# A change to a kernel

A Trainium2 kernel in Tile for eight cores. Each change is traced through the code before it is run; then its result is given, and at the end why.

## The inputs

From the reference program:

~~~python
kernel_name = 'mk_audio_tower_d1_tok_audfeat512_r4_ba0586'
~~~

The reference program's inputs, by name, type and shape, before any split over the cores:

~~~text
x: bfloat16 [16, 8008, 1]
L0_tok_W: bfloat16 [128, 64]
L0_tok_pos_embed: bfloat16 [1, 250, 128]
L0_attn_A: bfloat16 [2, 128, 16]
L0_attn_D_skip: bfloat16 [2, 128]
L0_attn_WB: bfloat16 [2, 128, 16]
L0_attn_bB: bfloat16 [2, 16]
L0_attn_WC: bfloat16 [2, 128, 16]
L0_attn_bC: bfloat16 [2, 16]
L0_attn_Wdt: bfloat16 [2, 128, 128]
L0_attn_bdt: bfloat16 [2, 128]
L0_attn_Wlin: bfloat16 [2, 128, 128]
L0_attn_blin: bfloat16 [2, 128]
L0_attn_Wdec: bfloat16 [128, 128]
L0_attn_bdec: bfloat16 [128]
L0_ffn_Wr: bfloat16 [128, 8]
L0_ffn_br: bfloat16 [8]
L0_ffn_W1: bfloat16 [8, 128, 512]
L0_ffn_b1: bfloat16 [8, 512]
L0_ffn_W2: bfloat16 [8, 512, 128]
L0_ffn_b2: bfloat16 [8, 128]
~~~

## The kernel

This version passes the check below.

~~~python
from concourse import mybir, bass
from concourse.masks import make_identity
from concourse.mybir import AluOpType as ALU, ActivationFunctionType as ACT
BF = mybir.dt.bfloat16
HF = mybir.dt.float16
F32 = mybir.dt.float32
L = 249
P = 125
LP = 2 * P
D, N, E, FF = 128, 16, 8, 512
NG = 16
XL = 8008
def input_shard_spec():
    return {"x": (("core_a", "core_b", "hbm"), None, None)}
def kernel(tc, ins, outs):
    nc = tc.nc
    out = outs[0]
    V, S, G, T = nc.vector, nc.scalar, nc.gpsimd, nc.tensor
    x, pos = ins["x"], ins["L0_tok_pos_embed"]
    def dram(t, offset, ap):
        a = t[tuple(slice(None) for _ in t.shape)]
        return bass.AP(a.tensor, offset, ap)
    with tc.sbuf_pool(name="const", bufs=1) as cp, tc.sbuf_pool(name="work", bufs=1) as wp, \
            tc.psum_pool(name="ps", bufs=1) as pp:
        def ct(shape, dt, name):
            return cp.tile(shape, dt, name=name)
        bufs_of = {"A": 2, "E": 2, "O": 1, "G": 1, "H": 1, "X": 1}
        def bank(shape, tag, name):
            return pp.tile(shape, F32, name=name, tag=tag, bufs=bufs_of[tag])
        S.preload_act_table_set("natural_log_exp_and_others")
        xr = ct([P, 2, 2, 64], BF, "xr")
        post = ct([P, 2, D], BF, "post")
        wtok = ct([D, 64], BF, "wtok")
        ident = ct([128, 128], BF, "ident")
        make_identity(nc, ident[:])
        wdt = ct([D, 2, D], BF, "wdt")
        wlin = ct([D, 2, D], BF, "wlin")
        wb = ct([D, 2, N], BF, "wb")
        wc = ct([D, 2, N], BF, "wc")
        at = ct([D, 2, N], BF, "at")
        wdec = ct([D, D], BF, "wdec")
        vr = ct([10, 128], BF, "vr")
        w1 = ct([D, E, FF], BF, "w1")
        w2 = ct([128, E, 4, D], BF, "w2")
        b1r = ct([E, FF], BF, "b1r")
        b2r = ct([E, D], BF, "b2r")
        wr = ct([D, E], BF, "wr")
        brr = ct([1, E], BF, "brr")
        bdr = ct([1, D], BF, "bdr")
        Q = nc.sync
        Q.dma_start(out=xr[:, 0, :, :], in_=dram(x, 0, [[64, P], [32, 2], [1, 64]]))
        S.dma_start(out=wtok[:], in_=ins["L0_tok_W"][:, :])
        Q.dma_start(out=xr[:P - 1, 1, :, :], in_=dram(x, XL, [[64, P - 1], [32, 2], [1, 64]]))
        Q.dma_start(out=xr[P - 1:P, 1, :, :], in_=dram(x, XL + 248 * 32, [[64, 1], [0, 2], [1, 64]]))
        S.dma_start(out=post[:P - 1, :, :], in_=pos[0, 0:248, :].rearrange("(p q) d -> p q d", q=2))
        S.dma_start(out=post[P - 1:P, :, :], in_=dram(pos, 248 * D, [[D, 1], [0, 2], [1, D]]))
        Q.dma_start(out=at[:], in_=ins["L0_attn_A"].rearrange("i k e -> k i e"))
        S.dma_start(out=wdt[:], in_=ins["L0_attn_Wdt"].rearrange("i k e -> k i e"))
        Q.dma_start(out=vr[2:4, :], in_=ins["L0_attn_bdt"][:, :])
        Q.dma_start(out=vr[0:2, :], in_=ins["L0_attn_D_skip"][:, :])
        Q.dma_start(out=vr[4:6, :], in_=ins["L0_attn_blin"][:, :])
        S.dma_start(out=vr[6:8, :].rearrange("p (j n) -> p j n", n=N), in_=dram(ins["L0_attn_bB"], 0, [[N, 2], [0, 8], [1, N]]))
        S.dma_start(out=vr[8:10, :].rearrange("p (j n) -> p j n", n=N), in_=dram(ins["L0_attn_bC"], 0, [[N, 2], [0, 8], [1, N]]))
        Q.dma_start(out=wb[:], in_=ins["L0_attn_WB"].rearrange("i k e -> k i e"))
        Q.dma_start(out=wc[:], in_=ins["L0_attn_WC"].rearrange("i k e -> k i e"))
        Q.dma_start(out=wlin[:], in_=ins["L0_attn_Wlin"].rearrange("i k e -> k i e"))
        Q.dma_start(out=wdec[:], in_=ins["L0_attn_Wdec"][:, :])
        Q.dma_start(out=bdr[:], in_=dram(ins["L0_attn_bdec"], 0, [[D, 1], [1, D]]))
        Q.dma_start(out=b1r[:], in_=ins["L0_ffn_b1"][:, :])
        Q.dma_start(out=b2r[:], in_=ins["L0_ffn_b2"][:, :])
        Q.dma_start(out=wr[:], in_=ins["L0_ffn_Wr"][:, :])
        Q.dma_start(out=brr[:], in_=dram(ins["L0_ffn_br"], 0, [[E, 1], [1, E]]))
        for e in range(0, E, 2):
            Q.dma_start(out=w1[:, e:e + 2, :], in_=ins["L0_ffn_W1"][e:e + 2].rearrange("e d f -> d e f"))
            Q.dma_start(out=w2[:, e:e + 2, :, :], in_=ins["L0_ffn_W2"][e:e + 2].rearrange("e (p c) d -> p e c d", c=4))
        ones = ct([1, 128], BF, "ones")
        V.memset(ones[:], 1.0)
        epst = ct([128, 1], F32, "epst")
        V.memset(epst[:], 1e-5)
        c30 = ct([128, 1], F32, "c30")
        V.memset(c30[:], 30.0)
        s0 = ct([128, 128, N], BF, "s0")
        V.tensor_copy(s0[:], ident[:].unsqueeze(2).to_broadcast([128, 128, N]))
        z = ct([128, 248], BF, "z")
        G.memset(z[:], 0.0)
        G.memset(z[:, 120:128], 1.0)
        G.affine_select(out=z[:, 120:128], in_=z[:, 120:128], compare_op=ALU.is_ge, fill=0.0, base=0,
                        pattern=[[-16, 8]], channel_multiplier=1)
        G.affine_select(out=z[:, 120:128], in_=z[:, 120:128], compare_op=ALU.is_ge, fill=0.0, base=15,
                        pattern=[[16, 8]], channel_multiplier=-1)
        NA = 3
        a_t = [ct([128, 4, L], F32, f"a{k}") for k in range(NA)]
        for k in range(NA):
            G.memset(a_t[k][:, :, 0:1], 0.0)
        yb = [[ct([128, LP], HF, f"yb{i}{b}") for b in range(2)] for i in range(2)]
        rb = [[ct([128, LP], HF, f"rb{i}{b}") for b in range(2)] for i in range(2)]
        for i in range(2):
            for b in range(2):
                G.memset(rb[i][b][:, L:], 0.0)
        sela = ct([128, 2, 128, N], BF, "sela")
        V.tensor_tensor(sela[:, 0], s0[:], at[:, 0].unsqueeze(1).to_broadcast([128, 128, N]), ALU.mult)
        G.tensor_tensor(sela[:, 1], s0[:], at[:, 1].unsqueeze(1).to_broadcast([128, 128, N]), ALU.mult)
        wbrep = ct([D, 2, 8, N], BF, "wbrep")
        wcrep = ct([D, 2, 8, N], BF, "wcrep")
        for i in range(2):
            G.tensor_copy(wbrep[:, i], wb[:, i].unsqueeze(1).to_broadcast([D, 8, N]))
            G.tensor_copy(wcrep[:, i], wc[:, i].unsqueeze(1).to_broadcast([D, 8, N]))
        cols = ct([128, 10], F32, "cols")
        nbdt = ct([128, 2], F32, "nbdt")
        dgd = ct([128, 2, 128], BF, "dgd")
        b1c = ct([128, 4, E], F32, "b1c")
        wf = ct([D, D], HF, "wf")
        brow = ct([1, D], HF, "brow")
        blb = ct([128, 1], BF, "blb")
        wlt = ct([D, D], BF, "wlt")
        wt = ct([64, D], BF, "wt")
        xt = ct([64, 2, 2, P], BF, "xt")
        def layernorm(h, xn, n, tag):
            st = wp.tile([P, n, 6], F32, name="st" + tag)
            mv = wp.tile([P, n, 2], F32, name="mv" + tag)
            ln = wp.tile([P, n], F32, name="ln" + tag)
            rs = wp.tile([P, n], F32, name="rs" + tag)
            for q in range(n):
                V.bn_stats(st[:, q, :], h[:, q, :])
            for q in range(n):
                V.bn_aggr(mv[:, q, :], st[:, q, :])
            S.activation(ln[:], mv[:, :, 1], ACT.Ln, bias=epst[:P, 0:1])
            S.activation(rs[:], ln[:], ACT.Exp, scale=-0.5)
            for q in range(n):
                V.tensor_scalar(xn[:, q, :], h[:, q, :], mv[:, q, 0:1], rs[:, q:q + 1], ALU.subtract, ALU.mult)
        def tok(h, b, first, close):
            for q in range(2):
                T.matmul(h[:, q, :], lhsT=xt[:, b, q, :], rhs=wt[:], start=(first and q == 0), stop=False, skip_group_check=True)
            T.matmul(h.rearrange("p q d -> p (q d)"), lhsT=ident[:P, :P], rhs=post[:].rearrange("p q d -> p (q d)"),
                     start=False, stop=close, skip_group_check=True)
        def untokens(ps, xn, first, last):
            v = ps.rearrange("d (p q) -> d q p", q=2)
            for q in range(2):
                T.matmul(v[:, q, :], lhsT=xn[:, q, :], rhs=ident[:P, :P], start=(first and q == 0), stop=(last and q == 1), skip_group_check=True)
        xn = wp.tile([P, 4, D], HF, name="xn")
        pw = bank([64, D], "G", "pw")
        T.matmul(pw[:], lhsT=wtok[:], rhs=ident[:], start=True, stop=True)
        S.copy(wt[:], pw[:])
        px = bank([64, 4, P], "A", "px")
        for k in range(4):
            T.matmul(px[:, k, :], lhsT=xr[:, k // 2, k % 2, :], rhs=ident[:P, :P], start=(k == 0), stop=(k == 3), skip_group_check=True)
        V.tensor_copy(xt[:].rearrange("k b q p -> k (b q) p"), px[:])
        h1 = bank([P, 4, D], "H", "h1")
        tok(h1[:, 0:2, :], 0, True, False)
        tok(h1[:, 2:4, :], 1, False, True)
        layernorm(h1, xn, 4, "0")
        py = bank([128, 2, LP], "X", "py")
        for b in range(2):
            untokens(py[:, b, :], xn[:, 2 * b:2 * b + 2, :], b == 0, b == 1)
        S.copy(yb[0][0][:], py[:, 0, :])
        S.copy(yb[0][1][:], py[:, 1, :])
        pv = bank([128, 10], "O", "pv")
        T.matmul(pv[:], lhsT=vr[:], rhs=ident[:10, :10], start=True, stop=True)
        V.tensor_copy(cols[:], pv[:])
        V.tensor_scalar(nbdt[:], cols[:, 2:4], -1.0, 30.0, ALU.mult, ALU.add)
        for i in range(2):
            G.tensor_scalar(dgd[:, i, :], ident[:], cols[:, i:i + 1], None, ALU.mult)
        st_ = {}
        def prologue(i, b):
            y = yb[i][b]
            if i == 1:
                pl = bank([128, 512], "G", "pl")
                T.matmul(pl[:, :LP], lhsT=wlin[:, 0, :], rhs=rb[0][b][:], start=True, stop=True)
                S.activation(y[:], pl[:, :LP], ACT.Identity, bias=cols[:, 4:5])
            yv = y[:, 0:L]
            pd = bank([128, 512], "G", "pd")
            T.matmul(pd[:, :L], lhsT=wdt[:, i, :], rhs=yv, start=True, stop=True)
            def t(name, dt):
                return wp.tile([128, L], dt, name=name, tag=name, bufs=2)
            rr, ee, ll = t("rr", F32), t("ee", F32), t("ll", F32)
            dt, u, bb, cb = t("dt", HF), t("u", HF), t("bb", HF), t("cb", HF)
            S.activation(rr[:], pd[:, :L], ACT.Relu, bias=nbdt[:, i:i + 1], scale=-1.0)
            S.activation(ee[:], rr[:], ACT.Exp, bias=c30[:, 0:1], scale=-1.0)
            S.activation(ll[:], ee[:], ACT.Ln, bias=1.0)
            V.scalar_tensor_tensor(dt[:], pd[:, :L], cols[:, 2 + i:3 + i], ll[:], ALU.add, ALU.max)
            V.tensor_tensor(u[:], dt[:], yv, ALU.mult)
            for wrep, dst, k in ((wbrep, bb, 6), (wcrep, cb, 8)):
                pbc = bank([128, 512], "G", "pbc")
                T.matmul(pbc[:, :L], lhsT=wrep[:, i].rearrange("k j n -> k (j n)"), rhs=yv, start=True, stop=True)
                S.activation(dst[:], pbc[:, :L], ACT.Identity, bias=cols[:, k + i:k + i + 1])
            st_[i, b] = (dt, u, bb, cb, yv)
        cnt = [0]
        def scan(i, b, steps):
            dt, u, bb, cb, yv = st_[i, b]
            for g0, ng in steps:
                if g0 == 0:
                    po = bank([128, 512], "O", "po")
                    st_["po", i, b] = po
                    T.matmul(po[:, :L], lhsT=dgd[:, i, :], rhs=yv, start=True, stop=False, skip_group_check=True)
                po = st_["po", i, b]
                a = a_t[cnt[0] % NA]
                cnt[0] += 1
                ue = wp.tile([128, 4, L], HF, name="ue", tag="ue", bufs=3)
                for k in range(0, ng, 2):
                    pa = bank([128, 512], "A", "pa")
                    pu = bank([128, 512], "E", "pu")
                    for m in range(2):
                        g = g0 + k + m
                        T.matmul(pa[:, m * L:m * L + L], lhsT=sela[:, i, g * 8:g * 8 + 8, :].rearrange("d j n -> d (j n)"), rhs=dt[:], start=(m == 0), stop=(m == 1), skip_group_check=True)
                    for m in range(2):
                        g = g0 + k + m
                        T.matmul(pu[:, m * L:m * L + L], lhsT=s0[:, g * 8:g * 8 + 8, :].rearrange("d j n -> d (j n)"), rhs=u[:], start=(m == 0), stop=(m == 1), skip_group_check=True)
                    S.activation(a[:, k:k + 2, 1:], pa[:, :2 * L].rearrange("p (g l) -> p g l", g=2)[:, :, 1:], ACT.Exp)
                    S.copy(ue[:, k:k + 2, :], pu[:, :2 * L].rearrange("p (g l) -> p g l", g=2))
                bt = wp.tile([128, 4, L], HF, name="bt", tag="bt", bufs=3)
                V.tensor_tensor(bt[:, :ng, :], ue[:, :ng, :], bb[:].unsqueeze(1).to_broadcast([128, ng, L]), ALU.mult)
                ht = wp.tile([128, 4, L], HF, name="ht", tag="ht", bufs=3)
                V.tensor_tensor_scan(ht[:, :ng, :].rearrange("p g c -> p (g c)"), a[:, :ng, :].rearrange("p g l -> p (g l)"),
                                     bt[:, :ng, :].rearrange("p g c -> p (g c)"), 0.0, ALU.mult, ALU.add)
                hc = wp.tile([128, 4, L], HF, name="hc", tag="hc", bufs=3)
                for k in range(0, ng, 2):
                    G.tensor_tensor(hc[:, k:k + 2, :], ht[:, k:k + 2, :], cb[:].unsqueeze(1).to_broadcast([128, 2, L]), ALU.mult)
                    for m in range(2):
                        g = g0 + k + m
                        T.matmul(po[:, :L], lhsT=z[:, 120 - 8 * g:248 - 8 * g], rhs=hc[:, k + m, :], start=False, stop=(g == NG - 1), skip_group_check=True)
        def epilogue(i, b):
            S.activation(rb[i][b][:, :L], st_["po", i, b][:, :L], ACT.Relu)
        def moe_head(b):
            h2 = bank([P, 2, D], "H", "h2")
            tok(h2[:], b, True, False)
            rv = rb[1][b][:].rearrange("d (p q) -> d q p", q=2)
            for q in range(2):
                T.matmul(h2[:, q, :], lhsT=ones[:, :P], rhs=brow[:], start=False, stop=False, skip_group_check=True)
                T.matmul(h2[:, q, :], lhsT=ones[:, :P], rhs=bdr[:], start=False, stop=False, skip_group_check=True)
                T.matmul(h2[:, q, :], lhsT=rv[:, q, :], rhs=wf[:], start=False, stop=(q == 1), skip_group_check=True)
            xn2 = wp.tile([P, 2, D], HF, name=f"xn2{b}")
            layernorm(h2, xn2, 2, f"m{b}")
            pq = bank([128, 512], "G", "pq")
            untokens(pq[:, :LP], xn2[:], True, True)
            xm = wp.tile([128, LP], HF, name=f"xm{b}")
            S.copy(xm[:], pq[:, :LP])
            xv = xm[:].rearrange("d (p q) -> d q p", q=2)
            pr = bank([P, 2, E], "G", "pr")
            for q in range(2):
                T.matmul(pr[:, q, :], lhsT=xv[:, q, :], rhs=wr[:], start=(q == 0), stop=False, skip_group_check=True)
                T.matmul(pr[:, q, :], lhsT=ones[:, :P], rhs=brr[:], start=False, stop=(q == 1), skip_group_check=True)
            def t(shape, name, dt=F32):
                return wp.tile(shape, dt, name=f"{name}{b}")
            lg, mx, ex, mk = t([P, 2, E], "lg"), t([P, 2, 8], "mx"), t([P, 2, E], "ex"), t([P, 2, E], "mk")
            sm, cw, cwb = t([P, 2], "sm"), t([P, 2, E], "cw"), t([P, 2, E], "cwb", HF)
            V.tensor_copy(lg[:], pr[:])
            for q in range(2):
                V.max(mx[:, q, :], lg[:, q, :])
            V.tensor_tensor(ex[:], lg[:], mx[:, :, 0:1].to_broadcast([P, 2, E]), ALU.subtract)
            S.activation(ex[:], ex[:], ACT.Exp)
            V.tensor_tensor(mk[:], lg[:], mx[:, :, 1:2].to_broadcast([P, 2, E]), ALU.is_ge)
            V.reduce_sum(sm[:], ex[:], axis=mybir.AxisListType.X)
            V.reciprocal(sm[:], sm[:])
            V.tensor_tensor(mk[:], mk[:], sm[:].unsqueeze(2).to_broadcast([P, 2, E]), ALU.mult)
            V.tensor_tensor(cw[:], ex[:], mk[:], ALU.mult)
            V.tensor_copy(cwb[:], cw[:])
            pc = bank([E, 2, P], "G", "pc")
            cwt = t([E, 2, P], "cwt", HF)
            for q in range(2):
                T.matmul(pc[:, q, :], lhsT=cwb[:, q, :], rhs=ident[:P, :P], start=(q == 0), stop=(q == 1), skip_group_check=True)
            V.tensor_copy(cwt[:], pc[:])
            for q in range(2):
                T.matmul(h2[:, q, :], lhsT=cwt[:, q, :], rhs=b2r[:], start=False, stop=(q == 1), skip_group_check=True)
            acc = t([P, 2, D], "acc")
            S.copy(acc[:], h2[:])
            st_["m", b] = (xm, cw, acc, t([P, 2, D], "mine", BF))
        def moe(b, es, tags, xtags, dve):
            xm, cw, acc, mine = st_["m", b]
            for e in es:
                w1v = w1[:, e, :].rearrange("d (p c) -> d c p", c=4)
                pe = bank([P, 2, D], xtags[e % len(xtags)], "pe")
                for c in range(4):
                    k = e * 4 + c
                    ph = bank([128, 512], tags[k % len(tags)], "ph")
                    T.matmul(ph[:, :LP], lhsT=w1v[:, c, :], rhs=xm[:], start=True, stop=True)
                    hh = wp.tile([128, LP], HF, name="hh", tag="hh", bufs=4)
                    if k % 3 in dve:
                        V.tensor_scalar(hh[:], ph[:, :LP], b1c[:, c, e:e + 1], 0.0, ALU.add, ALU.max)
                    else:
                        S.activation(hh[:], ph[:, :LP], ACT.Relu, bias=b1c[:, c, e:e + 1])
                    hv = hh[:].rearrange("f (p q) -> f q p", q=2)
                    for q in range(2):
                        T.matmul(pe[:, q, :], lhsT=hv[:, q, :], rhs=w2[:, e, c, :], start=(c == 0 and q == 0), stop=(c == 3 and q == 1), skip_group_check=True)
                for q in range(2):
                    dst = mine if e == E - 1 else acc
                    V.scalar_tensor_tensor(dst[:, q, :], pe[:, q, :], cw[:, q, e:e + 1], acc[:, q, :], ALU.mult, ALU.add)
        every = [ct([P, 8, 2, D], BF, f"every{b}") for b in range(2)]
        def gather(b):
            mine = st_["m", b][3]
            with tc.collective(replica_groups=[list(range(8))], shared_outs=[every[b][:]], sems=1) as cc:
                (recv,) = cc.sems
                cc.remote_dma_broadcast_einops(every[b][:].rearrange("p r q d -> p r (q d)"), mine[:].rearrange("p q d -> p (q d)"), remote_sem=recv, repeat="R p f -> S p R f")
                cc.wait_inc(recv, 16, acquire=[every[b][:]])
            ob = out.rearrange("(r b) l d -> b r l d", b=2)[b]
            Q.dma_start(out=ob[:, 0:248, :].rearrange("r (p q) d -> p r (q d)", q=2),
                        in_=every[b][:P - 1].rearrange("p r q d -> p r (q d)"))
            S.dma_start(out=ob[:, 248:249, :].rearrange("r l d -> l r d"), in_=every[b][P - 1:P, :, 0, :])
        full = [(0, 4), (4, 4), (8, 4), (12, 4)]
        prologue(0, 0)
        scan(0, 0, [(0, 2), (2, 2)])
        prologue(0, 1)
        scan(0, 0, full[1:])
        V.tensor_copy(blb[:], cols[:, 5:6])
        pwl = bank([D, D], "G", "pwl")
        T.matmul(pwl[:], lhsT=wlin[:, 1, :], rhs=ident[:], start=True, stop=True)
        S.copy(wlt[:], pwl[:])
        pwf = bank([D, D], "G", "pwf")
        T.matmul(pwf[:], lhsT=wlt[:], rhs=wdec[:], start=True, stop=True)
        S.copy(wf[:], pwf[:])
        pb = bank([1, D], "G", "pb")
        T.matmul(pb[:], lhsT=blb[:], rhs=wdec[:], start=True, stop=True)
        S.copy(brow[:], pb[:])
        pb1 = bank([128, 4 * E], "G", "pb1")
        for c in range(4):
            T.matmul(pb1[:, c * E:(c + 1) * E], lhsT=b1r[:].rearrange("e (p c) -> e c p", c=4)[:, c, :], rhs=ident[:E, :E],
                     start=(c == 0), stop=(c == 3), skip_group_check=True)
        S.copy(b1c[:].rearrange("p c e -> p (c e)"), pb1[:])
        scan(0, 1, full[:1])
        epilogue(0, 0)
        prologue(1, 0)
        scan(0, 1, full[1:])
        scan(1, 0, full[:1])
        epilogue(0, 1)
        prologue(1, 1)
        scan(1, 0, full[1:])
        scan(1, 1, full[:1])
        epilogue(1, 0)
        moe_head(0)
        scan(1, 1, full[1:2])
        moe(0, range(0, 2), "E", "X", ())
        scan(1, 1, full[2:3])
        moe(0, range(2, 4), "E", "X", ())
        scan(1, 1, [(12, 2), (14, 2)])
        epilogue(1, 1)
        moe_head(1)
        moe(0, range(4, 8), "EA", "XO", (2,))
        gather(0)
        moe(1, range(0, 8), "EA", "XO", (2,))
        gather(1)
~~~

## The check

Each version is built for the chip and then run in the instruction-level simulator with its race detector on. The run must end, and the outputs must be finite and agree with the reference within bounds. A version can fail by a data race, a semaphore race, a deadlock, NaN or inf, wrong values, a read of memory that it has not written, or a refusal by the build. The simulator fills memory that was never written with NaN and refuses most reads of bytes that still belong to an earlier tile. Tile gives a tile its slot at its first write; tiles of one tag take their slots in the order in which the code first writes them, while other ready work may be reordered; a deadlock over slots is found when the kernel is built.

## Change 1, to the kernel above

~~~diff
--- before.py
+++ after.py
@@ -21,7 +21,7 @@
         a = t[tuple(slice(None) for _ in t.shape)]
         return bass.AP(a.tensor, offset, ap)
     with tc.sbuf_pool(name="const", bufs=1) as cp, tc.sbuf_pool(name="work", bufs=1) as wp, \
-            tc.psum_pool(name="ps", bufs=1) as pp:
+            tc.psum_pool(name="ps", bufs=1) as pp, tc.tile_pool(name="dr", bufs=1, space=bass.MemoryType.DRAM) as dp:
         def ct(shape, dt, name):
             return cp.tile(shape, dt, name=name)
         bufs_of = {"A": 2, "E": 2, "O": 1, "G": 1, "H": 1, "X": 1}
@@ -41,46 +41,48 @@
         wdec = ct([D, D], BF, "wdec")
         vr = ct([10, 128], BF, "vr")
         w1 = ct([D, E, FF], BF, "w1")
+        w1z = ct([D, E, FF], BF, "w1z")
+        w1p = ct([D, E, FF], HF, "w1p")
         w2 = ct([128, E, 4, D], BF, "w2")
-        b1r = ct([E, FF], BF, "b1r")
         b2r = ct([E, D], BF, "b2r")
         wr = ct([D, E], BF, "wr")
-        brr = ct([1, E], BF, "brr")
+        wrz = ct([D, E], BF, "wrz")
+        wrp = ct([D, E], HF, "wrp")
         bdr = ct([1, D], BF, "bdr")
         Q = nc.sync
-        Q.dma_start(out=xr[:, 0, :, :], in_=dram(x, 0, [[64, P], [32, 2], [1, 64]]))
+        V.memset(xr[:, :, 1, :], 0.0)
+        Q.dma_start(out=xr[:, :, 0, :], in_=dram(x, 0, [[64, P], [XL, 2], [1, 64]]))
         S.dma_start(out=wtok[:], in_=ins["L0_tok_W"][:, :])
-        Q.dma_start(out=xr[:P - 1, 1, :, :], in_=dram(x, XL, [[64, P - 1], [32, 2], [1, 64]]))
-        Q.dma_start(out=xr[P - 1:P, 1, :, :], in_=dram(x, XL + 248 * 32, [[64, 1], [0, 2], [1, 64]]))
-        S.dma_start(out=post[:P - 1, :, :], in_=pos[0, 0:248, :].rearrange("(p q) d -> p q d", q=2))
-        S.dma_start(out=post[P - 1:P, :, :], in_=dram(pos, 248 * D, [[D, 1], [0, 2], [1, D]]))
+        Q.dma_start(out=xr[:P - 1, :, 1, :], in_=dram(x, 32, [[64, P - 1], [XL, 2], [1, 64]]))
+        S.dma_start(out=post[:], in_=pos[0, :, :].rearrange("(p q) d -> p q d", q=2))
         Q.dma_start(out=at[:], in_=ins["L0_attn_A"].rearrange("i k e -> k i e"))
         S.dma_start(out=wdt[:], in_=ins["L0_attn_Wdt"].rearrange("i k e -> k i e"))
         Q.dma_start(out=vr[2:4, :], in_=ins["L0_attn_bdt"][:, :])
+        S.dma_start(out=wb[:], in_=ins["L0_attn_WB"].rearrange("i k e -> k i e"))
         Q.dma_start(out=vr[0:2, :], in_=ins["L0_attn_D_skip"][:, :])
+        S.dma_start(out=wc[:], in_=ins["L0_attn_WC"].rearrange("i k e -> k i e"))
         Q.dma_start(out=vr[4:6, :], in_=ins["L0_attn_blin"][:, :])
         S.dma_start(out=vr[6:8, :].rearrange("p (j n) -> p j n", n=N), in_=dram(ins["L0_attn_bB"], 0, [[N, 2], [0, 8], [1, N]]))
-        S.dma_start(out=vr[8:10, :].rearrange("p (j n) -> p j n", n=N), in_=dram(ins["L0_attn_bC"], 0, [[N, 2], [0, 8], [1, N]]))
-        Q.dma_start(out=wb[:], in_=ins["L0_attn_WB"].rearrange("i k e -> k i e"))
-        Q.dma_start(out=wc[:], in_=ins["L0_attn_WC"].rearrange("i k e -> k i e"))
-        Q.dma_start(out=wlin[:], in_=ins["L0_attn_Wlin"].rearrange("i k e -> k i e"))
-        Q.dma_start(out=wdec[:], in_=ins["L0_attn_Wdec"][:, :])
-        Q.dma_start(out=bdr[:], in_=dram(ins["L0_attn_bdec"], 0, [[D, 1], [1, D]]))
-        Q.dma_start(out=b1r[:], in_=ins["L0_ffn_b1"][:, :])
-        Q.dma_start(out=b2r[:], in_=ins["L0_ffn_b2"][:, :])
-        Q.dma_start(out=wr[:], in_=ins["L0_ffn_Wr"][:, :])
-        Q.dma_start(out=brr[:], in_=dram(ins["L0_ffn_br"], 0, [[E, 1], [1, E]]))
-        for e in range(0, E, 2):
-            Q.dma_start(out=w1[:, e:e + 2, :], in_=ins["L0_ffn_W1"][e:e + 2].rearrange("e d f -> d e f"))
-            Q.dma_start(out=w2[:, e:e + 2, :, :], in_=ins["L0_ffn_W2"][e:e + 2].rearrange("e (p c) d -> p e c d", c=4))
-        ones = ct([1, 128], BF, "ones")
-        V.memset(ones[:], 1.0)
-        epst = ct([128, 1], F32, "epst")
-        V.memset(epst[:], 1e-5)
-        c30 = ct([128, 1], F32, "c30")
-        V.memset(c30[:], 30.0)
+        Q.dma_start(out=vr[8:10, :].rearrange("p (j n) -> p j n", n=N), in_=dram(ins["L0_attn_bC"], 0, [[N, 2], [0, 8], [1, N]]))
+        def late_loads():
+            Q.dma_start(out=wlin[:], in_=ins["L0_attn_Wlin"].rearrange("i k e -> k i e"))
+            Q.dma_start(out=wdec[:], in_=ins["L0_attn_Wdec"][:, :])
+            Q.dma_start(out=bdr[:], in_=dram(ins["L0_attn_bdec"], 0, [[D, 1], [1, D]]))
+            Q.dma_start(out=b2r[:], in_=ins["L0_ffn_b2"][:, :])
+            Q.dma_start(out=wr[:], in_=ins["L0_ffn_Wr"][:, :])
+            Q.dma_start(out=wrz[:], in_=dram(ins["L0_ffn_Wr"], 0, [[0, D], [1, E]]))
+            for e in range(0, E, 2):
+                Q.dma_start(out=w1[:, e:e + 2, :], in_=ins["L0_ffn_W1"][e:e + 2].rearrange("e d f -> d e f"))
+                Q.dma_start(out=w1z[:, e:e + 2, :], in_=dram(ins["L0_ffn_W1"], e * D * FF, [[0, D], [D * FF, 2], [1, FF]]))
+                Q.dma_start(out=w2[:, e:e + 2, :, :], in_=ins["L0_ffn_W2"][e:e + 2].rearrange("e (p c) d -> p e c d", c=4))
         s0 = ct([128, 128, N], BF, "s0")
         V.tensor_copy(s0[:], ident[:].unsqueeze(2).to_broadcast([128, 128, N]))
+        ones = ct([1, 128], BF, "ones")
+        G.memset(ones[:], 1.0)
+        epst = ct([128, 1], F32, "epst")
+        G.memset(epst[:], 1e-5)
+        c30 = ct([128, 1], F32, "c30")
+        G.memset(c30[:], 30.0)
         z = ct([128, 248], BF, "z")
         G.memset(z[:], 0.0)
         G.memset(z[:, 120:128], 1.0)
@@ -88,34 +90,30 @@
                         pattern=[[-16, 8]], channel_multiplier=1)
         G.affine_select(out=z[:, 120:128], in_=z[:, 120:128], compare_op=ALU.is_ge, fill=0.0, base=15,
                         pattern=[[16, 8]], channel_multiplier=-1)
-        NA = 3
+        NA = 4
         a_t = [ct([128, 4, L], F32, f"a{k}") for k in range(NA)]
         for k in range(NA):
             G.memset(a_t[k][:, :, 0:1], 0.0)
         yb = [[ct([128, LP], HF, f"yb{i}{b}") for b in range(2)] for i in range(2)]
         rb = [[ct([128, LP], HF, f"rb{i}{b}") for b in range(2)] for i in range(2)]
+        xn2 = [ct([P, 2, D], HF, f"xn2{b}") for b in range(2)]
         for i in range(2):
+            G.memset(xn2[i][:, :, 0:1], 1.0)
             for b in range(2):
                 G.memset(rb[i][b][:, L:], 0.0)
         sela = ct([128, 2, 128, N], BF, "sela")
-        V.tensor_tensor(sela[:, 0], s0[:], at[:, 0].unsqueeze(1).to_broadcast([128, 128, N]), ALU.mult)
-        G.tensor_tensor(sela[:, 1], s0[:], at[:, 1].unsqueeze(1).to_broadcast([128, 128, N]), ALU.mult)
         wbrep = ct([D, 2, 8, N], BF, "wbrep")
         wcrep = ct([D, 2, 8, N], BF, "wcrep")
-        for i in range(2):
-            G.tensor_copy(wbrep[:, i], wb[:, i].unsqueeze(1).to_broadcast([D, 8, N]))
-            G.tensor_copy(wcrep[:, i], wc[:, i].unsqueeze(1).to_broadcast([D, 8, N]))
         cols = ct([128, 10], F32, "cols")
         nbdt = ct([128, 2], F32, "nbdt")
         dgd = ct([128, 2, 128], BF, "dgd")
-        b1c = ct([128, 4, E], F32, "b1c")
         wf = ct([D, D], HF, "wf")
         brow = ct([1, D], HF, "brow")
         blb = ct([128, 1], BF, "blb")
         wlt = ct([D, D], BF, "wlt")
         wt = ct([64, D], BF, "wt")
         xt = ct([64, 2, 2, P], BF, "xt")
-        def layernorm(h, xn, n, tag):
+        def stats(h, n, tag):
             st = wp.tile([P, n, 6], F32, name="st" + tag)
             mv = wp.tile([P, n, 2], F32, name="mv" + tag)
             ln = wp.tile([P, n], F32, name="ln" + tag)
@@ -126,42 +124,34 @@
                 V.bn_aggr(mv[:, q, :], st[:, q, :])
             S.activation(ln[:], mv[:, :, 1], ACT.Ln, bias=epst[:P, 0:1])
             S.activation(rs[:], ln[:], ACT.Exp, scale=-0.5)
-            for q in range(n):
-                V.tensor_scalar(xn[:, q, :], h[:, q, :], mv[:, q, 0:1], rs[:, q:q + 1], ALU.subtract, ALU.mult)
+            return mv, rs
+        def normalize(h, xn, mv, rs, lo):
+            for q in range(2):
+                V.tensor_scalar(xn[:, q, lo:], h[:, q, lo:], mv[:, q, 0:1], rs[:, q:q + 1], ALU.subtract, ALU.mult)
         def tok(h, b, first, close):
             for q in range(2):
                 T.matmul(h[:, q, :], lhsT=xt[:, b, q, :], rhs=wt[:], start=(first and q == 0), stop=False, skip_group_check=True)
             T.matmul(h.rearrange("p q d -> p (q d)"), lhsT=ident[:P, :P], rhs=post[:].rearrange("p q d -> p (q d)"),
                      start=False, stop=close, skip_group_check=True)
-        def untokens(ps, xn, first, last):
+        def untokens(ps, xn):
             v = ps.rearrange("d (p q) -> d q p", q=2)
             for q in range(2):
-                T.matmul(v[:, q, :], lhsT=xn[:, q, :], rhs=ident[:P, :P], start=(first and q == 0), stop=(last and q == 1), skip_group_check=True)
-        xn = wp.tile([P, 4, D], HF, name="xn")
-        pw = bank([64, D], "G", "pw")
-        T.matmul(pw[:], lhsT=wtok[:], rhs=ident[:], start=True, stop=True)
-        S.copy(wt[:], pw[:])
-        px = bank([64, 4, P], "A", "px")
-        for k in range(4):
-            T.matmul(px[:, k, :], lhsT=xr[:, k // 2, k % 2, :], rhs=ident[:P, :P], start=(k == 0), stop=(k == 3), skip_group_check=True)
-        V.tensor_copy(xt[:].rearrange("k b q p -> k (b q) p"), px[:])
-        h1 = bank([P, 4, D], "H", "h1")
-        tok(h1[:, 0:2, :], 0, True, False)
-        tok(h1[:, 2:4, :], 1, False, True)
-        layernorm(h1, xn, 4, "0")
-        py = bank([128, 2, LP], "X", "py")
-        for b in range(2):
-            untokens(py[:, b, :], xn[:, 2 * b:2 * b + 2, :], b == 0, b == 1)
-        S.copy(yb[0][0][:], py[:, 0, :])
-        S.copy(yb[0][1][:], py[:, 1, :])
-        pv = bank([128, 10], "O", "pv")
-        T.matmul(pv[:], lhsT=vr[:], rhs=ident[:10, :10], start=True, stop=True)
-        V.tensor_copy(cols[:], pv[:])
-        V.tensor_scalar(nbdt[:], cols[:, 2:4], -1.0, 30.0, ALU.mult, ALU.add)
-        for i in range(2):
-            G.tensor_scalar(dgd[:, i, :], ident[:], cols[:, i:i + 1], None, ALU.mult)
+                T.matmul(v[:, q, :], lhsT=xn[:, q, :], rhs=ident[:P, :P], start=(q == 0), stop=(q == 1), skip_group_check=True)
         st_ = {}
-        def prologue(i, b):
+        xn = [wp.tile([P, 2, D], HF, name=f"xn{b}") for b in range(2)]
+        def tokens(b):
+            px = bank([64, 2, P], "AE"[b], "px")
+            for q in range(2):
+                T.matmul(px[:, q, :], lhsT=xr[:, b, q, :], rhs=ident[:P, :P], start=(q == 0), stop=(q == 1), skip_group_check=True)
+            V.tensor_copy(xt[:, b], px[:])
+            h1 = bank([P, 2, D], "HX"[b], "h1")
+            tok(h1[:], b, True, True)
+            mv, rs = stats(h1, 2, f"t{b}")
+            normalize(h1, xn[b], mv, rs, 0)
+            py = bank([128, 512], "AE"[b], "py")
+            untokens(py[:, :LP], xn[b])
+            S.copy(yb[0][b][:], py[:, :LP])
+        def pro_a(i, b):
             y = yb[i][b]
             if i == 1:
                 pl = bank([128, 512], "G", "pl")
@@ -177,70 +167,112 @@
             S.activation(rr[:], pd[:, :L], ACT.Relu, bias=nbdt[:, i:i + 1], scale=-1.0)
             S.activation(ee[:], rr[:], ACT.Exp, bias=c30[:, 0:1], scale=-1.0)
             S.activation(ll[:], ee[:], ACT.Ln, bias=1.0)
+            st_[i, b] = (dt, u, bb, cb, yv, pd, ll)
+        def pro_bc(i, b):
+            dt, u, bb, cb, yv, pd, ll = st_[i, b]
+            for wrep, dst, k, tag in ((wbrep, bb, 6, "X"), (wcrep, cb, 8, "X")):
+                pbc = bank([128, 512], tag, "pbc")
+                T.matmul(pbc[:, :L], lhsT=wrep[:, i].rearrange("k j n -> k (j n)"), rhs=yv, start=True, stop=True)
+                S.activation(dst[:], pbc[:, :L], ACT.Identity, bias=cols[:, k + i:k + i + 1])
+        def pro_b(i, b):
+            dt, u, bb, cb, yv, pd, ll = st_[i, b]
             V.scalar_tensor_tensor(dt[:], pd[:, :L], cols[:, 2 + i:3 + i], ll[:], ALU.add, ALU.max)
             V.tensor_tensor(u[:], dt[:], yv, ALU.mult)
-            for wrep, dst, k in ((wbrep, bb, 6), (wcrep, cb, 8)):
-                pbc = bank([128, 512], "G", "pbc")
-                T.matmul(pbc[:, :L], lhsT=wrep[:, i].rearrange("k j n -> k (j n)"), rhs=yv, start=True, stop=True)
-                S.activation(dst[:], pbc[:, :L], ACT.Identity, bias=cols[:, k + i:k + i + 1])
-            st_[i, b] = (dt, u, bb, cb, yv)
-        cnt = [0]
-        def scan(i, b, steps):
-            dt, u, bb, cb, yv = st_[i, b]
-            for g0, ng in steps:
-                if g0 == 0:
-                    po = bank([128, 512], "O", "po")
-                    st_["po", i, b] = po
-                    T.matmul(po[:, :L], lhsT=dgd[:, i, :], rhs=yv, start=True, stop=False, skip_group_check=True)
-                po = st_["po", i, b]
-                a = a_t[cnt[0] % NA]
-                cnt[0] += 1
-                ue = wp.tile([128, 4, L], HF, name="ue", tag="ue", bufs=3)
-                for k in range(0, ng, 2):
-                    pa = bank([128, 512], "A", "pa")
+        uscr = [dp.tile([128, L], HF, name=f"uscr{b}") for b in range(2)]
+        def spread(b):
+            u = st_[1, b][1]
+            Q.dma_start(out=uscr[b][:], in_=u[:])
+            for s in range(1, 4):
+                ue = wp.tile([128, 4, L], HF, name="ue", tag="ue", bufs=6)
+                src = uscr[b][:]
+                Q.dma_start(out=ue[:], in_=bass.AP(src.tensor, src.offset + s * 32 * L, [[L, 8], [0, N], [8 * L, 4], [1, L]]))
+                st_["ue", 8 + 4 * b + s] = ue
+        def place(s):
+            return s // 8, (s // 4) % 2, (s % 4) * 4
+        def front(s):
+            i, b, g0 = place(s)
+            dt, u, bb, cb, yv, pd, ll = st_[i, b]
+            if g0 == 0:
+                po = bank([128, 512], "O", "po")
+                st_["po", i, b] = po
+            a = a_t[s % NA]
+            st_["a", s] = a
+            byd = ("ue", s) in st_
+            if not byd:
+                st_["ue", s] = wp.tile([128, 4, L], HF, name="ue", tag="ue", bufs=6)
+            ue = st_["ue", s]
+            for k in range(0, 4, 2):
+                pa = bank([128, 512], "A", "pa")
+                for m in range(2):
+                    g = g0 + k + m
+                    T.matmul(pa[:, m * L:m * L + L], lhsT=sela[:, i, g * 8:g * 8 + 8, :].rearrange("d j n -> d (j n)"), rhs=dt[:], start=(m == 0), stop=(m == 1), skip_group_check=True)
+                S.activation(a[:, k:k + 2, 1:], pa[:, :2 * L].rearrange("p (g l) -> p g l", g=2)[:, :, 1:], ACT.Exp)
+                if not byd:
                     pu = bank([128, 512], "E", "pu")
                     for m in range(2):
                         g = g0 + k + m
-                        T.matmul(pa[:, m * L:m * L + L], lhsT=sela[:, i, g * 8:g * 8 + 8, :].rearrange("d j n -> d (j n)"), rhs=dt[:], start=(m == 0), stop=(m == 1), skip_group_check=True)
-                    for m in range(2):
-                        g = g0 + k + m
                         T.matmul(pu[:, m * L:m * L + L], lhsT=s0[:, g * 8:g * 8 + 8, :].rearrange("d j n -> d (j n)"), rhs=u[:], start=(m == 0), stop=(m == 1), skip_group_check=True)
-                    S.activation(a[:, k:k + 2, 1:], pa[:, :2 * L].rearrange("p (g l) -> p g l", g=2)[:, :, 1:], ACT.Exp)
                     S.copy(ue[:, k:k + 2, :], pu[:, :2 * L].rearrange("p (g l) -> p g l", g=2))
-                bt = wp.tile([128, 4, L], HF, name="bt", tag="bt", bufs=3)
-                V.tensor_tensor(bt[:, :ng, :], ue[:, :ng, :], bb[:].unsqueeze(1).to_broadcast([128, ng, L]), ALU.mult)
-                ht = wp.tile([128, 4, L], HF, name="ht", tag="ht", bufs=3)
-                V.tensor_tensor_scan(ht[:, :ng, :].rearrange("p g c -> p (g c)"), a[:, :ng, :].rearrange("p g l -> p (g l)"),
-                                     bt[:, :ng, :].rearrange("p g c -> p (g c)"), 0.0, ALU.mult, ALU.add)
-                hc = wp.tile([128, 4, L], HF, name="hc", tag="hc", bufs=3)
-                for k in range(0, ng, 2):
-                    G.tensor_tensor(hc[:, k:k + 2, :], ht[:, k:k + 2, :], cb[:].unsqueeze(1).to_broadcast([128, 2, L]), ALU.mult)
-                    for m in range(2):
-                        g = g0 + k + m
-                        T.matmul(po[:, :L], lhsT=z[:, 120 - 8 * g:248 - 8 * g], rhs=hc[:, k + m, :], start=False, stop=(g == NG - 1), skip_group_check=True)
+        def btmul(s, parts=1):
+            i, b, g0 = place(s)
+            bb = st_[i, b][2]
+            bt = wp.tile([128, 4, L], HF, name="bt", tag="bt", bufs=3)
+            st_["bt", s] = bt
+            ng = 4 // parts
+            for k in range(0, 4, ng):
+                V.tensor_tensor(bt[:, k:k + ng], st_["ue", s][:, k:k + ng], bb[:].unsqueeze(1).to_broadcast([128, ng, L]), ALU.mult)
+        def scan(s, parts=1):
+            ht = wp.tile([128, 4, L], HF, name="ht", tag="ht", bufs=3)
+            st_["ht", s] = ht
+            ng = 4 // parts
+            for k in range(0, 4, ng):
+                V.tensor_tensor_scan(ht[:, k:k + ng].rearrange("p g c -> p (g c)"), st_["a", s][:, k:k + ng].rearrange("p g l -> p (g l)"),
+                                     st_["bt", s][:, k:k + ng].rearrange("p g c -> p (g c)"), 0.0, ALU.mult, ALU.add)
+        def cmul(s, eng=(None, None)):
+            i, b, g0 = place(s)
+            cb = st_[i, b][3]
+            hc = wp.tile([128, 4, L], HF, name="hc", tag="hc", bufs=3)
+            st_["hc", s] = hc
+            for k in range(0, 4, 2):
+                (eng[k // 2] or G).tensor_tensor(hc[:, k:k + 2, :], st_["ht", s][:, k:k + 2, :], cb[:].unsqueeze(1).to_broadcast([128, 2, L]), ALU.mult)
+        def red(s):
+            i, b, g0 = place(s)
+            po = st_["po", i, b]
+            if g0 == 0:
+                T.matmul(po[:, :L], lhsT=dgd[:, i, :], rhs=st_[i, b][4], start=True, stop=False, skip_group_check=True)
+            for k in range(4):
+                g = g0 + k
+                T.matmul(po[:, :L], lhsT=z[:, 120 - 8 * g:248 - 8 * g], rhs=st_["hc", s][:, k, :], start=False, stop=(g == NG - 1), skip_group_check=True)
         def epilogue(i, b):
             S.activation(rb[i][b][:, :L], st_["po", i, b][:, :L], ACT.Relu)
-        def moe_head(b):
+        def t2(b, shape, name, dt=F32):
+            return wp.tile(shape, dt, name=f"{name}{b}")
+        def head_h2(b):
             h2 = bank([P, 2, D], "H", "h2")
+            st_["h2", b] = h2
             tok(h2[:], b, True, False)
             rv = rb[1][b][:].rearrange("d (p q) -> d q p", q=2)
             for q in range(2):
                 T.matmul(h2[:, q, :], lhsT=ones[:, :P], rhs=brow[:], start=False, stop=False, skip_group_check=True)
                 T.matmul(h2[:, q, :], lhsT=ones[:, :P], rhs=bdr[:], start=False, stop=False, skip_group_check=True)
                 T.matmul(h2[:, q, :], lhsT=rv[:, q, :], rhs=wf[:], start=False, stop=(q == 1), skip_group_check=True)
-            xn2 = wp.tile([P, 2, D], HF, name=f"xn2{b}")
-            layernorm(h2, xn2, 2, f"m{b}")
+        def head_stats(b):
+            st_["ln", b] = stats(st_["h2", b], 2, f"m{b}")
+        def head_norm(b):
+            normalize(st_["h2", b], xn2[b], *st_["ln", b], 1)
+        def head_xm(b):
             pq = bank([128, 512], "G", "pq")
-            untokens(pq[:, :LP], xn2[:], True, True)
-            xm = wp.tile([128, LP], HF, name=f"xm{b}")
+            untokens(pq[:, :LP], xn2[b])
+            xm = t2(b, [128, LP], "xm", HF)
+            st_["xm", b] = xm
             S.copy(xm[:], pq[:, :LP])
-            xv = xm[:].rearrange("d (p q) -> d q p", q=2)
+        def router(b):
+            xv = st_["xm", b][:].rearrange("d (p q) -> d q p", q=2)
+            h2 = st_["h2", b]
             pr = bank([P, 2, E], "G", "pr")
             for q in range(2):
-                T.matmul(pr[:, q, :], lhsT=xv[:, q, :], rhs=wr[:], start=(q == 0), stop=False, skip_group_check=True)
-                T.matmul(pr[:, q, :], lhsT=ones[:, :P], rhs=brr[:], start=False, stop=(q == 1), skip_group_check=True)
-            def t(shape, name, dt=F32):
-                return wp.tile(shape, dt, name=f"{name}{b}")
+                T.matmul(pr[:, q, :], lhsT=xv[:, q, :], rhs=wrp[:], start=(q == 0), stop=(q == 1), skip_group_check=True)
+            t = lambda shape, name, dt=F32: t2(b, shape, name, dt)
             lg, mx, ex, mk = t([P, 2, E], "lg"), t([P, 2, 8], "mx"), t([P, 2, E], "ex"), t([P, 2, E], "mk")
             sm, cw, cwb = t([P, 2], "sm"), t([P, 2, E], "cw"), t([P, 2, E], "cwb", HF)
             V.tensor_copy(lg[:], pr[:])
@@ -263,30 +295,35 @@
                 T.matmul(h2[:, q, :], lhsT=cwt[:, q, :], rhs=b2r[:], start=False, stop=(q == 1), skip_group_check=True)
             acc = t([P, 2, D], "acc")
             S.copy(acc[:], h2[:])
-            st_["m", b] = (xm, cw, acc, t([P, 2, D], "mine", BF))
-        def moe(b, es, tags, xtags, dve):
-            xm, cw, acc, mine = st_["m", b]
-            for e in es:
-                w1v = w1[:, e, :].rearrange("d (p c) -> d c p", c=4)
-                pe = bank([P, 2, D], xtags[e % len(xtags)], "pe")
-                for c in range(4):
-                    k = e * 4 + c
-                    ph = bank([128, 512], tags[k % len(tags)], "ph")
-                    T.matmul(ph[:, :LP], lhsT=w1v[:, c, :], rhs=xm[:], start=True, stop=True)
-                    hh = wp.tile([128, LP], HF, name="hh", tag="hh", bufs=4)
-                    if k % 3 in dve:
-                        V.tensor_scalar(hh[:], ph[:, :LP], b1c[:, c, e:e + 1], 0.0, ALU.add, ALU.max)
-                    else:
-                        S.activation(hh[:], ph[:, :LP], ACT.Relu, bias=b1c[:, c, e:e + 1])
-                    hv = hh[:].rearrange("f (p q) -> f q p", q=2)
-                    for q in range(2):
-                        T.matmul(pe[:, q, :], lhsT=hv[:, q, :], rhs=w2[:, e, c, :], start=(c == 0 and q == 0), stop=(c == 3 and q == 1), skip_group_check=True)
+            st_["m", b] = (cw, acc, t([P, 2, D], "mine", BF))
+        def up(b, e, tags, dve=()):
+            w1v = w1p[:, e, :].rearrange("d (p c) -> d c p", c=4)
+            hh = wp.tile([128, 4, LP], HF, name="hh", tag="hh", bufs=10)
+            st_["hh", b, e] = hh
+            for c in range(0, 4, 2):
+                k = e * 2 + c // 2
+                ph = bank([128, 512], tags[k % len(tags)], "ph")
+                for m in range(2):
+                    T.matmul(ph[:, m * LP:m * LP + LP], lhsT=w1v[:, c + m, :], rhs=st_["xm", b][:], start=(m == 0), stop=(m == 1), skip_group_check=True)
+                dst = hh[:, c:c + 2, :].rearrange("f c t -> f (c t)")
+                if k % 5 in dve:
+                    V.tensor_scalar(dst, ph[:, :2 * LP], 0.0, None, ALU.max)
+                else:
+                    S.activation(dst, ph[:, :2 * LP], ACT.Relu)
+        def down(b, e, xtags):
+            cw, acc, mine = st_["m", b]
+            hh = st_["hh", b, e]
+            pe = bank([P, 2, D], xtags[e % len(xtags)], "pe")
+            for c in range(4):
+                hv = hh[:, c, :].rearrange("f (p q) -> f q p", q=2)
                 for q in range(2):
-                    dst = mine if e == E - 1 else acc
-                    V.scalar_tensor_tensor(dst[:, q, :], pe[:, q, :], cw[:, q, e:e + 1], acc[:, q, :], ALU.mult, ALU.add)
+                    T.matmul(pe[:, q, :], lhsT=hv[:, q, :], rhs=w2[:, e, c, :], start=(c == 0 and q == 0), stop=(c == 3 and q == 1), skip_group_check=True)
+            for q in range(2):
+                dst = mine if e == E - 1 else acc
+                V.scalar_tensor_tensor(dst[:, q, :], pe[:, q, :], cw[:, q, e:e + 1], acc[:, q, :], ALU.mult, ALU.add)
         every = [ct([P, 8, 2, D], BF, f"every{b}") for b in range(2)]
         def gather(b):
-            mine = st_["m", b][3]
+            mine = st_["m", b][2]
             with tc.collective(replica_groups=[list(range(8))], shared_outs=[every[b][:]], sems=1) as cc:
                 (recv,) = cc.sems
                 cc.remote_dma_broadcast_einops(every[b][:].rearrange("p r q d -> p r (q d)"), mine[:].rearrange("p q d -> p (q d)"), remote_sem=recv, repeat="R p f -> S p R f")
@@ -295,45 +332,106 @@
             Q.dma_start(out=ob[:, 0:248, :].rearrange("r (p q) d -> p r (q d)", q=2),
                         in_=every[b][:P - 1].rearrange("p r q d -> p r (q d)"))
             S.dma_start(out=ob[:, 248:249, :].rearrange("r l d -> l r d"), in_=every[b][P - 1:P, :, 0, :])
-        full = [(0, 4), (4, 4), (8, 4), (12, 4)]
-        prologue(0, 0)
-        scan(0, 0, [(0, 2), (2, 2)])
-        prologue(0, 1)
-        scan(0, 0, full[1:])
-        V.tensor_copy(blb[:], cols[:, 5:6])
-        pwl = bank([D, D], "G", "pwl")
-        T.matmul(pwl[:], lhsT=wlin[:, 1, :], rhs=ident[:], start=True, stop=True)
-        S.copy(wlt[:], pwl[:])
-        pwf = bank([D, D], "G", "pwf")
-        T.matmul(pwf[:], lhsT=wlt[:], rhs=wdec[:], start=True, stop=True)
-        S.copy(wf[:], pwf[:])
-        pb = bank([1, D], "G", "pb")
-        T.matmul(pb[:], lhsT=blb[:], rhs=wdec[:], start=True, stop=True)
-        S.copy(brow[:], pb[:])
-        pb1 = bank([128, 4 * E], "G", "pb1")
-        for c in range(4):
-            T.matmul(pb1[:, c * E:(c + 1) * E], lhsT=b1r[:].rearrange("e (p c) -> e c p", c=4)[:, c, :], rhs=ident[:E, :E],
-                     start=(c == 0), stop=(c == 3), skip_group_check=True)
-        S.copy(b1c[:].rearrange("p c e -> p (c e)"), pb1[:])
-        scan(0, 1, full[:1])
-        epilogue(0, 0)
-        prologue(1, 0)
-        scan(0, 1, full[1:])
-        scan(1, 0, full[:1])
-        epilogue(0, 1)
-        prologue(1, 1)
-        scan(1, 0, full[1:])
-        scan(1, 1, full[:1])
-        epilogue(1, 0)
-        moe_head(0)
-        scan(1, 1, full[1:2])
-        moe(0, range(0, 2), "E", "X", ())
-        scan(1, 1, full[2:3])
-        moe(0, range(2, 4), "E", "X", ())
-        scan(1, 1, [(12, 2), (14, 2)])
+        def weights_attn():
+            V.tensor_copy(blb[:], cols[:, 5:6])
+            pwl = bank([D, D], "X", "pwl")
+            T.matmul(pwl[:], lhsT=wlin[:, 1, :], rhs=ident[:], start=True, stop=True)
+            S.copy(wlt[:], pwl[:])
+        def weights_dec():
+            pwf = bank([D, D], "X", "pwf")
+            T.matmul(pwf[:], lhsT=wlt[:], rhs=wdec[:], start=True, stop=True)
+            pb = bank([1, D], "H", "pb")
+            T.matmul(pb[:], lhsT=blb[:], rhs=wdec[:], start=True, stop=True)
+            S.copy(wf[:], pwf[:])
+            S.copy(brow[:], pb[:])
+        def weights_router():
+            G.tensor_tensor(wrp[:], wr[:], wrz[:], ALU.subtract)
+            G.dma_start(out=wrp[0:1, :], in_=dram(ins["L0_ffn_br"], 0, [[E, 1], [1, E]]))
+        def weights_up(e):
+            G.tensor_tensor(w1p[:, e, :], w1[:, e, :], w1z[:, e, :], ALU.subtract)
+            G.dma_start(out=w1p[0:1, e, :], in_=ins["L0_ffn_b1"][e:e + 1, :])
+        EN = mybir.EngineType
+        with tc.manual_schedule(engines={EN.PE, EN.DVE, EN.Activation, EN.Pool}):
+            pw = bank([64, D], "G", "pw")
+            T.matmul(pw[:], lhsT=wtok[:], rhs=ident[:], start=True, stop=True)
+            S.copy(wt[:], pw[:])
+            tokens(0)
+            for wsrc, wdst in ((wb, wbrep), (wc, wcrep)):
+                G.tensor_copy(wdst[:], wsrc[:].unsqueeze(2).to_broadcast([D, 2, 8, N]))
+            pv = bank([128, 10], "O", "pv")
+            T.matmul(pv[:], lhsT=vr[:], rhs=ident[:10, :10], start=True, stop=True)
+            V.tensor_copy(cols[:], pv[:])
+            V.tensor_scalar(nbdt[:], cols[:, 2:4], -1.0, 30.0, ALU.mult, ALU.add)
+            pro_a(0, 0)
+            V.tensor_tensor(sela[:, 0], s0[:], at[:, 0].unsqueeze(1).to_broadcast([128, 128, N]), ALU.mult)
+            pro_b(0, 0)
+            pro_bc(0, 0)
+            for i in range(2):
+                G.tensor_scalar(dgd[:, i, :], ident[:], cols[:, i:i + 1], None, ALU.mult)
+            front(0)
+            tokens(1)
+            front(1)
+            btmul(0, 2)
+            for s in range(16):
+                if s == 0:
+                    pro_a(0, 1)
+                if s == 1:
+                    pro_b(0, 1)
+                    pro_bc(0, 1)
+                if s == 2:
+                    weights_attn()
+                if s == 3:
+                    weights_dec()
+                if s + 2 < 16:
+                    front(s + 2)
+                if s + 1 < 16:
+                    btmul(s + 1)
+                scan(s, 2 if s in (0, 15) else 1)
+                cmul(s, (V, G) if s == 15 else (None, None))
+                if s == 0:
+                    G.tensor_tensor(sela[:, 1], s0[:], at[:, 1].unsqueeze(1).to_broadcast([128, 128, N]), ALU.mult)
+                    late_loads()
+                if s == 4:
+                    weights_router()
+                if 5 <= s <= 12:
+                    weights_up(s - 5)
+                if s > 0:
+                    red(s - 1)
+                if s in (4, 8, 12):
+                    i, b, _ = place(s - 1)
+                    epilogue(i, b)
+                if s in (4, 8):
+                    pro_a(1, s // 4 - 1)
+                    pro_bc(1, s // 4 - 1)
+                if s in (5, 9):
+                    pro_b(1, s // 4 - 1)
+                    spread(s // 4 - 1)
+                if s == 12:
+                    head_h2(0)
+                    head_stats(0)
+                if s == 13:
+                    head_norm(0)
+                    head_xm(0)
+                    up(0, 0, "E")
+                    up(0, 1, "E")
+                if s == 14:
+                    up(0, 2, "E")
+                    up(0, 3, "E")
+            red(15)
         epilogue(1, 1)
-        moe_head(1)
-        moe(0, range(4, 8), "EA", "XO", (2,))
-        gather(0)
-        moe(1, range(0, 8), "EA", "XO", (2,))
+        head_h2(1)
+        head_stats(1)
+        head_norm(1)
+        head_xm(1)
+        router(0)
+        for e in range(4, 8):
+            up(0, e, "EA", (2, 4))
+        router(1)
+        for e in range(8):
+            down(0, e, "XO")
+            if e == 7:
+                gather(0)
+            up(1, e, "EA", (2, 4))
+        for e in range(8):
+            down(1, e, "XO")
         gather(1)
~~~

### Trace

1. The hunks, in order:
   - A DRAM pool `dp` is added. `bufs_of` stays as context: A 2, E 2, O 1, G 1, H 1, X 1.
   - Loads: `w1z`, `w1p`, `wrz`, `wrp` are new; `b1r` and `brr` go. `xr` is memset, then loaded by two DMAs; `post` becomes one DMA; the later weights move into `late_loads`.
   - Constants: memsets move to GpSimd, NA becomes 4, `xn2` becomes two const tiles with column 0 set to 1.0.
   - `layernorm` splits into `stats` and `normalize`; `tokens(b)` uses tags A/E and H/X.
   - The prologue splits into `pro_a`, `pro_bc` (tag X) and `pro_b`; `spread` sends `u` through `uscr` in DRAM into `ue` (6 slots).
   - The scan splits into `front`, `btmul`, `scan`, `cmul`, `red`.
   - `moe_head` splits into `head_h2`, `head_stats`, `head_norm`, `head_xm`, `router`; `moe` splits into `up` (`hh`, 10 slots) and `down`.
   - The main order is rewritten under `tc.manual_schedule`, with a tail outside it.

2. `xr` load. For q=0 the last element read is 8008 + 124*64 + 63 = 16007, below 2*8008 = 16016. For q=1 the rows p = 0..123 end at 8008 + 32 + 123*64 + 63 = 15975. Row 124 of q=1 keeps the memset zero, so it is written before `px` reads it. Closed by `V.memset(xr[:, :, 1, :], 0.0)`.

3. `post` load: `pos[0, :, :].rearrange("(p q) d -> p q d", q=2)` needs exactly 250 rows to fit [125, 2, 128]. The inputs above list `L0_tok_pos_embed` as [1, 250, 128], so it fits.

4. Does replacing the biases by row 0 keep the arithmetic? A normalized row sums to zero, so x_0 equals minus the sum of the rest. Then the product is the sum over d>=1 of x_d (W_d − W_0). `w1p` holds that difference, its row 0 holds the bias, and `xn2` column 0 is 1.0, untouched because `normalize` starts at `lo` = 1. The bias DMA casts BF to HF and is issued on `G`; the Trainium skill's page "DMA: Bandwidth & Descriptors" allows casts only from GpSimd. The arithmetic closes.

5. `spread`: partition (j, n), slot k of step s reads row 32s + 8k + j of `uscr`. With g = 4s + k, the old selector gave row 8g + j, the same row. The last row is 96 + 24 + 7 = 127, inside. The source has shape [8, 16, 4, 249] against a destination [128, 4, 249]; whether the builder accepts equal counts under different shapes is not visible in the printed lines. The ordering of the DRAM write before the hand-built read rests on Tile's tracking of `src.tensor`, also not visible.

6. `ue` slots under the in-order engines. First writes run 0 to 7, then 9, 10, 11 (`spread(0)` at s=5), 8 (`front(8)` at s=6), 13, 14, 15 (s=9), 12 (`front(12)` at s=10). With six slots, tile 15 is the fifteenth and needs `ue` 9, read by `btmul(9)` at s=8. Tile 12 is the sixteenth and needs `ue` 10, read by `btmul(10)` at s=9. Both come earlier in code, so no cycle arises here.

7. Other scan tiles.
   - `a`: `front(s+2)` overwrites the buffer last read by `scan(s-2)`; four buffers suffice.
   - `bb` of (1,0), written at s=4, replaces (0,0), last read by `btmul(3)` at s=2. `cb` of (0,0) was last read by `cmul(3)` at s=3.
   - `dt` of (1,0) is written at s=5; (0,0) was last read by `front(3)` at s=1.
   - `po` is first written in `red`: for (0,1) that is `red(4)` at s=5, after `epilogue(0, 0)` at s=4.

8. Tag G inside the block, one slot. `pd` of (0,1) is written at s=0 and last read by `pro_b` at s=1, with no G tile between. `pl` is read before `pd` at s=4, and that `pd` is read by `pro_b` at s=5. `pq` of head 0 comes at s=13 and is copied to `xm`. No cycle inside the block.

9. Tag X inside the block: each `pbc` is read by its activation before the next; `h1` of `tokens(1)` is read by `normalize` before `pro_bc(0, 1)`; `pwl` and `pwf` are copied at once. It closes.

10. Tag H, one slot. `h1` of `tokens(0)` ends early, and `pb` at s=3 is copied to `brow` at s=3. At s=12 `head_h2(0)` writes `h2` of sample 0. Who reads it last? `head_norm(0)` reads it at s=13, but `router(0)` still adds to it with `T.matmul(h2[:, q, :], lhsT=cwt[:, q, :], rhs=b2r[:], start=False, ...)` and then runs `S.copy(acc[:], h2[:])`. No trip of the loop calls `router(0)`.

11. The tail reads: `epilogue(1, 1)`, `head_h2(1)`, `head_stats(1)`, `head_norm(1)`, `head_xm(1)`, `router(0)`. `head_h2(1)` takes `bank([P, 2, D], "H", "h2")` while sample 0's `h2` still has accesses to come in `router(0)`. Its first matmul therefore needs the only H slot, which is released after `acc` of sample 0 is copied.

12. Could the scheduler move `router(0)` ahead, since the tail is outside `manual_schedule`? `router(0)` needs `pr` on tag G, then `pc` on G. Tag G has one slot, and its tiles are first written in code order: `pq` of `head_xm(1)` comes before `pr` of `router(0)`. So `pr` waits for sample 1's `pq`. That `pq` comes from `untokens(pq[:, :LP], xn2[b])`, which reads `xn2[1]`, which `normalize` computes from sample 1's `h2`.

13. The cycle is closed: `h2`(1) waits for the release of `h2`(0); that waits for the bias matmul and `acc` copy of `router(0)`; those wait for `cwt`, hence `pc`(0) and `pr`(0); those follow `pq`(1) on G; `pq`(1) needs `xn2[1]`, hence `h2`(1). Before the change, `moe_head(0)` ran whole, ending in the `acc` copy, before `moe_head(1)` took the H bank. Nothing in the new tail replaces that order.

14. Remaining places. `hh` has ten slots: eight tiles of sample 0 exist before `down(0, 0)`, and each later `up(1, e)` follows `down(0, e)`, so at most eight are live. SBUF growth is moderate: two 8 KiB weights, one 4 KB `a` buffer, three more `ue` and the `hh` tiles, far from the limit. PSUM remains 2+2+1+1+1+1 = 8 banks.

15. Weighing: the slot cycle over H and G does not depend on timing, and it would be found when the kernel is built. The open shape question of step 5 could stop tracing earlier, but no printed line shows that it does. The forecast is a deadlock over slots, with `head_h2(1)` waiting on `router(0)`.

Verdict before the run: it deadlocks (chance of passing: 4 in 100).

### Result

The version deadlocked.

~~~text
concourse.bass_interp.DeadlockException: Deadlock detected!
Tile h2_881 (needed by I-882, InstMatmult from kernel.py::133) is waiting for a slot of tag 'H' of pool 'ps' (bufs=1); all of that tag's slots are held by h2_771.
Tile pe_1046 (needed by I-1047, InstMatmult from kernel.py::320) is waiting for a slot of tag 'X' of pool 'ps' (bufs=1); all of that tag's slots are held by pe_1006.
Tile pe_1066 (needed by I-1067, InstMatmult from kernel.py::320) is waiting for a slot of tag 'O' of pool 'ps' (bufs=1); all of that tag's slots are held by pe_1026.
If the tiles on a line above must be live at the same time, raise bufs= for their tag or give some of them another tag.
Core 0, ins I-883, InstMatmult from kernel.py::133 deadlocked waiting for instruction I-882, InstMatmult from kernel.py::133 to start in instruction I-883
Core 0, ins I-884, InstMatmult from kernel.py::134 deadlocked waiting for instruction I-882, InstMatmult from kernel.py::133 to start in instruction I-884
Core 0, ins I-884, InstMatmult from kernel.py::134 deadlocked waiting for instruction I-883, InstMatmult from kernel.py::133 to start in instruction I-884
Core 0, ins I-885, InstMatmult from kernel.py::256 deadlocked waiting for instruction I-882, InstMatmult from kernel.py::133 to start in instruction I-885
Core 0, ins I-885, InstMatmult from kernel.py::256 deadlocked waiting for instruction I-884, InstMatmult from kernel.py::134 to start in instruction I-885
Core 0, ins I-885, InstMatmult from kernel.py::256 deadlocked waiting for instruction I-883, InstMatmult from kernel.py::133 to start in instruction I-885
Core 0, ins I-886, InstMatmult from kernel.py::257 deadlocked waiting for instruction I-884, InstMatmult from kernel.py::134 to start in instruction I-886
Core 0, ins I-886, InstMatmult from kernel.py::257 deadlocked waiting for instruction I-883, InstMatmult from kernel.py::133 to start in instruction I-886
[cut]
~~~

## Trying a fix

Steps 10 to 13 of the trace found this fault. `h2_881` is sample 1's `h2`, whose first matmul I-882 needs the one H slot; `h2_771` is sample 0's, still owed to `router(0)`. The two `pe` lines likely follow, since `down(0, e)` needs that router's `cw`.

~~~diff
--- before.py
+++ after.py
@@ -420,9 +420,9 @@
             red(15)
         epilogue(1, 1)
+        router(0)
         head_h2(1)
         head_stats(1)
         head_norm(1)
         head_xm(1)
-        router(0)
         for e in range(4, 8):
             up(0, e, "EA", (2, 4))
~~~

With `router(0)` first, `pr` and `pc` of sample 0 precede sample 1's `pq` on tag G, and the `acc` copy frees H before `head_h2(1)`. Both `pe` lines should go too, as `cw` and `acc` then exist. No tile or bank is added, and `hh` still fits its ten slots. What remains is what the deadlock may have hidden: the order of the `uscr` write before its hand-built reads, and the values of the folded biases. Chance of passing: 84 in 100.

The patched version was refused by the build.

~~~text
ValueError: Unable to balance aps with more than 3 dims for APs ue_565 and uscr0_195 with shapes [128, 4, 1, 249] and [8, 16, 4, 249]; aps [[996, 128], [249, 4], [1, 1], [1, 249]] and [[249, 8], [0, 16], [1992, 4], [1, 249]]
Generated at kernel.py:188
ant_traceback:   File "test.py", line 546, in test_kernel
_ret = kernel(tc, ins, outs)
File "kernel.py", line 408, in kernel
spread(s // 4 - 1)
File "kernel.py", line 188, in spread
Q.dma_start(out=ue[:], in_=bass.AP(src.tensor, src.offset + s * 32 * L, [[L, 8], [0, N], [8 * L, 4], [1, L]]))
I-566:  SP DMACopy wait:S[DMAHW0_88]>=64 wait:S[DMAHW7_88]>=64 out=[sym_ap(ue_565)] in=[sym_ap(uscr0_195)] queue=qSPDynamicHW mode=Copy oob_is_err=True cce_op=AluOpType.bypass single_packet=False ant_dge_precooked=False  update:S[DMAHW0_88]+=16 layer=timed_kernel
~~~

### A second try, on top of the first

The slot deadlock no longer shows; the build now refuses a second fault that it hid, the open shape question of step 5. In `spread`, the load of `ue` at kernel.py:188 pairs a destination [128, 4, 249], printed as [128, 4, 1, 249], with a source [8, 16, 4, 249]. The source needs four dimensions: step 249 over j, step 0 over n, step 1992 over k, and the row. Steps 249 and 0 cannot merge, nor can 1992 and 1, and the message allows at most three. The line is the change's own. A repair must keep every DMA within three dimensions and put row 32s + 8k + j on partitions 16j to 16j + 15. One DMA per j gives both sides [16, 4, 249]. A split over k would set the 128 partitions against 8 by 16, within three dimensions too.

~~~diff
--- before.py
+++ after.py
@@ -186,5 +186,6 @@
                 ue = wp.tile([128, 4, L], HF, name="ue", tag="ue", bufs=6)
                 src = uscr[b][:]
-                Q.dma_start(out=ue[:], in_=bass.AP(src.tensor, src.offset + s * 32 * L, [[L, 8], [0, N], [8 * L, 4], [1, L]]))
+                for j in range(8):
+                    Q.dma_start(out=ue[j * N:(j + 1) * N], in_=bass.AP(src.tensor, src.offset + (s * 32 + j) * L, [[0, N], [8 * L, 4], [1, L]]))
                 st_["ue", 8 + 4 * b + s] = ue
         def place(s):
~~~

Both sides now have shape [16, 4, 249], the three-dimension broadcast form that the `w1z` load already uses. The eight writes cover all 128 partitions, and the last row read is 96 + 7 + 24 = 127. The loads grow from 6 to 48, but the order of the `ue` tiles stays. The risks left are Tile's tracking of the hand-built reads behind the write of `uscr`, and the values, which no run has reached. Chance of passing: 84 in 100.

The patched version passed the check.

The run confirms both patches together: the slots no longer deadlock, and the loads of `ue` build and give values within bounds; the patched version was not run on a chip. It cures both faults. What it gives up is the change's place for `router(0)` behind sample 1's head, and six larger loads. Calling `router(0)` at `s == 14` would also precede `head_h2(1)`, but was not tried; nor was the split over k.

## Why change 1 failed

Two rules decide the case. A slot passes on only after its holder's last access, and tiles of one tag are first written in code order; the second is the check's stated rule. The kernel before the change kept both by running all of `moe_head(0)`, `acc` copy included, before `moe_head(1)`.

The second fault has its own rule, which the refusal states: the builder must bring both sides of a DMA to at most three dimensions. Equal element counts are not enough when broadcast and strided dimensions will not merge. The kernel before the change filled `ue` by matmuls and `S.copy`, so it had no such load.

On a chip. The build stops while the instructions are being ordered, so no program exists and nothing reaches a chip.

The trace in hindsight. The forecast was right, for the real cause of the deadlock. Steps 10 to 13 decided it. Step 5 also left open whether the builder accepts the unlike shapes; the first try's run answered no, a second fault that the deadlock had hidden. Step 15 feared that such a doubt might stop the kernel earlier; it showed later. The ordering of the DRAM read in step 5 is settled for the check by the passing run, as are the folded biases of step 4. In step 14, "at most eight are live" holds in code order, since the tail may run an `up(1, e)` ahead of `down(0, e)` and the ten slots bound the count; "far from the limit" was not summed. Step 6 paired the `ue` slots by the order of first writes. A slot comes free at its holder's last read, so tile 15 needs nine releases, the ninth by `btmul(8)` at s=7, and tile 12 needs ten, the tenth by `btmul(9)` at s=8; its finding of no cycle stands. The first try's forecast named the order of the `uscr` write and reads and the values of the folded biases, but passed over the shape of those reads.

To carry over. When a helper is split and its parts are interleaved across samples, follow each one-slot tile to its last access, then check that this access does not queue, through another one-slot tag, behind work that needs the same slot. For a hand-built DMA, count the dimensions that cannot merge as well as the elements, and do not drop that doubt because another fault shows first.
